# A change to a kernel

A Trainium2 kernel in Tile for eight cores. Each change is traced through the code before it is run; then its result is given, and at the end why.

## The inputs

From the reference program:

~~~python
kernel_name = 'mk_seq_preln_d1_jaxref_r8_6ce528'
_drawn_inputs = setup_float32
def setup_float32(seed: int=0):
    np.random.seed(seed)
    _w = jnp.asarray
    def _L0_attn_setup():
        import jax, jax.numpy as jnp
        import numpy as np
        key = jax.random.key(0)
        ks = jax.random.split(key, 5)
        B, S, D = (1, 512, 256)
        H, Dh = (16, 128)
        scale = 1.0 / np.sqrt(D).astype(np.float32)
        return {'x': jax.random.normal(ks[0], (B, S, D), dtype=jnp.float32), 'W_K': jax.random.normal(ks[1], (H, Dh, D), dtype=jnp.float32) * scale, 'W_Q': jax.random.normal(ks[2], (H, Dh, D), dtype=jnp.float32) * scale, 'W_V': jax.random.normal(ks[3], (H, Dh, D), dtype=jnp.float32) * scale, 'W_O': jax.random.normal(ks[4], (D, H * Dh), dtype=jnp.float32) * scale}
    _L0_attn_in = _L0_attn_setup()
    def _L0_ffn_setup():
        import jax, jax.numpy as jnp
        import numpy as np
        EPS = 1e-08
        def _quantize(w):
            gamma = jnp.mean(jnp.abs(w))
            return jnp.clip(jnp.round(w / (gamma + EPS)), -1.0, 1.0)
        def _bitlinear(x, w):
            return jnp.matmul(x, _quantize(w).T)
        key = jax.random.key(0)
        k1, k2, k3, k4 = jax.random.split(key, 4)
        d, h = (256, 704)
        x = jax.random.normal(k1, (4, 256, d), dtype=jnp.float32)
        w1 = jax.random.normal(k2, (h, d), dtype=jnp.float32)
        w2 = jax.random.normal(k3, (h, d), dtype=jnp.float32)
        w3 = jax.random.normal(k4, (d, h), dtype=jnp.float32)
        return {'x': x, 'w1': w1, 'w2': w2, 'w3': w3}
    _L0_ffn_in = _L0_ffn_setup()
    _d = {'L0_attn_x': _L0_attn_in['x'], 'L0_attn_W_K': _L0_attn_in['W_K'], 'L0_attn_W_Q': _L0_attn_in['W_Q'], 'L0_attn_W_V': _L0_attn_in['W_V'], 'L0_attn_W_O': _L0_attn_in['W_O'], 'L0_ffn_w1': _L0_ffn_in['w1'], 'L0_ffn_w2': _L0_ffn_in['w2'], 'L0_ffn_w3': _L0_ffn_in['w3']}
    _x0 = _d['L0_attn_x']
    _d['L0_attn_x'] = jax.random.normal(jax.random.fold_in(jax.random.key(0), 1), (4, 1024, 256), dtype=_x0.dtype)
    del _x0
    return _d
def setup_float32(seed=0):
    import zlib
    import numpy as np
    out = dict(_drawn_inputs(seed))
    spreads = {}
    factors = {}
    for name, (base, spread) in spreads.items():
        noise = np.random.default_rng([zlib.crc32(name.encode()), seed]).standard_normal(out[name].shape)
        drawn = base * np.exp(spread * noise) if base else spread * noise
        out[name] = jnp.asarray(drawn.astype(out[name].dtype))
    for name, factor in factors.items():
        out[name] = (out[name] * factor).astype(out[name].dtype)
    return out
def setup_inputs():
    return {k: jnp.asarray(v).astype(jnp.bfloat16) for k, v in setup_float32(0).items()}
~~~

## The kernel

This version passes the check below.

~~~python
from concourse import mybir
import concourse.bass as bass
from concourse.libnrt import (
    PhysicalAddress,
    get_dma_mask_from_physical,
    logical_to_physical_core_id,
)
BF = mybir.dt.bfloat16
F32 = mybir.dt.float32
ACTF = mybir.ActivationFunctionType
OP = mybir.AluOpType
AX = mybir.AxisListType
POOL = mybir.EngineType.Pool
GROUP = [list(range(8))]
def input_shard_spec():
    return {
        "L0_attn_x": (("core_a", "core_b"), None, None),
        "L0_attn_W_K": ("hbm", None, None),
        "L0_attn_W_Q": ("hbm", None, None),
        "L0_attn_W_V": ("hbm", None, None),
        "L0_attn_W_O": (None, "hbm"),
    }
def route(arm, rank):
    logical = arm.logical - arm.logical % 8 + rank
    phys = logical_to_physical_core_id(logical, arm.node_id_4, trn_type="TRN2")
    pa = PhysicalAddress.from_phys(phys, node_id=arm.node_id_4)
    return pa.pnc, pa.rid, get_dma_mask_from_physical(arm.pa.phys, phys)
def bits(mask, n=16):
    out = 0
    for e in range(16):
        if mask >> e & 1 and n:
            out |= 1 << e
            n -= 1
    return out
def popcount(mask):
    return bin(mask).count("1")
class Plan:
    HOP = 0.18
    def __init__(self, psum):
        self.tasks, self.done, self.now = [], {}, 0.0
        self.free = dict(act=0.0, dve=0.0, pool=0.0)
        self.held = {k: [0.0] * n for k, n in psum.items()}
    def add(self, name, fn, pe=0.0, after=(), chain=(), psum=None, bufs=1):
        self.tasks.append((name, fn, pe, after, chain, psum, bufs))
    def ready(self, task):
        name, fn, pe, after, chain, psum, bufs = task
        if any(a not in self.done for a in after):
            return None
        at = max([self.done[a] for a in after], default=0.0)
        if psum:
            at = max(at, *self.held[psum][:bufs])
        return at
    def emit(self, task):
        name, fn, pe, after, chain, psum, bufs = task
        at = max(self.now, self.ready(task)) if pe else self.ready(task)
        if pe:
            self.now = at + pe
            at = self.now
        picks, first = [], None
        for step in chain:
            ends = {e: max(at + self.HOP, self.free.get(e, 0.0)) + us for e, us in step.items()}
            e = min(ends, key=ends.get)
            self.free[e] = at = ends[e]
            first = at if first is None else first
            if len(step) > 1:
                picks.append(e)
        if psum:
            self.held[psum] = self.held[psum][bufs:] + [first + self.HOP] * bufs
        self.done[name] = at + self.HOP
        fn(*picks)
    def run(self):
        while self.tasks:
            best = None
            for task in sorted(self.tasks, key=lambda t: t[2] > 0):
                at = self.ready(task)
                if at is None:
                    continue
                if at <= self.now:
                    best = (at, task)
                    break
                if best is None or at < best[0] - 1e-9:
                    best = (at, task)
            assert best, [t[0] for t in self.tasks]
            self.tasks.remove(best[1])
            self.emit(best[1])
def kernel(tc, ins, outs):
    nc = tc.nc
    x, wk, wq, wv, wo = (ins["L0_attn_" + k] for k in ("x", "W_K", "W_Q", "W_V", "W_O"))
    w1, w2, w3 = (ins["L0_ffn_" + k] for k in ("w1", "w2", "w3"))
    out = outs[0]
    H = 8
    HID = 704
    KO = [0, 128, 256, 384, 512, 576]
    PE = mybir.EngineType.PE
    DVE = mybir.EngineType.DVE
    ACT = mybir.EngineType.Activation
    SC = 1.0 / float(128.0) ** 0.5
    with (
        tc.sbuf_pool(name="const", bufs=1) as cp,
        tc.sbuf_pool(name="work", bufs=2) as wp,
        tc.sbuf_pool(name="probs", bufs=30) as pp,
        tc.psum_pool(name="ps_s", bufs=4) as ps_s,
        tc.psum_pool(name="ps_z", bufs=2) as ps_z,
        tc.psum_pool(name="ps_m", bufs=2) as ps_m,
    ):
        xs = cp.tile([128, 8, 256], BF, name="xs")
        xv = x[0].rearrange("(t p) d -> p t d", p=128)
        for i in range(4):
            eng = nc.sync if i % 2 == 0 else nc.scalar
            eng.dma_start(out=xs[:, 2 * i : 2 * i + 2, :], in_=xv[:, 2 * i : 2 * i + 2, :])
        wqT = cp.tile([128, 2, H * 128], BF, name="wqT")
        wkT = cp.tile([128, 2, H * 128], BF, name="wkT")
        wvT = cp.tile([128, 2, H * 128], BF, name="wvT")
        woT = cp.tile([128, H, 256], BF, name="woT")
        w1T = cp.tile([128, 2, HID], BF, name="w1T")
        w2T = cp.tile([128, 2, HID], BF, name="w2T")
        w3T = cp.tile([128, 6, 256], BF, name="w3T")
        for src, dst in ((wq, wqT), (wk, wkT), (wv, wvT)):
            nc.sync.dma_start(out=dst[:], in_=src.rearrange("h p d -> (h p) d"), transpose=True)
        nc.sync.dma_start(out=w1T[:], in_=w1[:, :], transpose=True)
        nc.sync.dma_start(out=w2T[:], in_=w2[:, :], transpose=True)
        nc.sync.dma_start(out=w3T[:, 0:5, :], in_=w3[:, 0:640], transpose=True)
        nc.sync.dma_start(out=w3T[:, 5, :], in_=w3[:, 576:704], transpose=True)
        nc.sync.dma_start(out=woT[:], in_=wo[:, :], transpose=True)
        par_s = nc.sync.partition_id() % 2
        par_pe = []
        xo = cp.tile([128, 4, 256], BF, name="xo")
        xmv = x[0].rearrange("(c h p) d -> h p c d", h=2, p=128)
        nc.sync.dma_start(
            out=xo[:], in_=xmv[bass.ds(1 - par_s, 1), :, :, :].rearrange("o p c d -> (o p) c d")
        )
        ident = cp.tile([128, 128], BF, name="ident")
        nc.gpsimd.memset(ident[:], 1.0)
        nc.gpsimd.affine_select(
            out=ident[:], in_=ident[:], pattern=[[-1, 128]], compare_op=OP.is_equal,
            fill=0.0, base=0, channel_multiplier=1,
        )
        tri = cp.tile([128, 2, 128], BF, name="tri")
        nc.gpsimd.memset(tri[:], 1.0)
        nc.gpsimd.affine_select(
            out=tri[:], in_=tri[:], pattern=[[0, 2], [1, 128]], compare_op=OP.is_ge, fill=0.0, base=0,
            channel_multiplier=-1,
        )
        ones_f = cp.tile([128, 128], F32, name="ones_f")
        nc.vector.memset(ones_f[:], 1.0)
        epsc = cp.tile([128, 1], F32, name="epsc")
        nc.vector.memset(epsc[:], 1e-5)
        mhalf = cp.tile([128, 2], F32, name="mhalf")
        nc.vector.memset(mhalf[:], -0.5)
        warm = cp.tile([128, 512], BF, name="warm")
        nc.vector.memset(warm[:], 0.5)
        qk = cp.tile([128, H, 2, 1024], BF, name="qk")
        V = cp.tile([128, 8, H, 130], BF, name="V")
        nc.gpsimd.memset(V[:, :, :, 128:130], 1.0)
        xT = cp.tile([128, 2, 1024], BF, name="xT")
        xh = cp.tile([128, 8, 256], BF, name="xh")
        gat = cp.tile([128, 4, 8, 256], BF, name="gat")
        recv = cp.tile([128, 4, 256], F32, name="recv")
        send = cp.tile([128, 4, 256], F32, name="send")
        def heat(n):
            p = ps_z.tile([128, 512], F32, name="heat", tag="z")
            for _ in range(n):
                nc.tensor.matmul(p[:], warm[:, 0:128], warm[:], start=True, stop=True)
        late = []
        def stats_of(a):
            st = wp.tile([128, 6], F32, name="st", tag="st", bufs=8)
            nc.vector.bn_stats(st[:], a)
            return st[:]
        def stats(src, dst):
            sts = [wp.tile([128, 6], F32, name="st", tag="st", bufs=8) for _ in src]
            for st, a in zip(sts, src):
                nc.vector.bn_stats(st[:], a)
            for st, b in zip(sts, dst):
                nc.vector.bn_aggr(b, st[:])
        def normalize(dst, src, mv, rs):
            nc.vector.tensor_scalar(
                out=dst, in0=src, scalar1=mv[:, 0:1], scalar2=rs, op0=OP.subtract, op1=OP.mult
            )
        mv1 = cp.tile([128, 8, 2], F32, name="mv1")
        ve1 = cp.tile([128, 8], F32, name="ve1")
        rs1 = cp.tile([128, 8], F32, name="rs1")
        nb1 = cp.tile([128, 8], F32, name="nb1")
        def ln_stats(i):
            ts = range(2 * i, 2 * i + 2)
            stats([xs[:, t, :] for t in ts], [mv1[:, t, :] for t in ts])
        def ln_pow(i):
            sl = slice(2 * i, 2 * i + 2)
            nc.vector.tensor_scalar(out=ve1[:, sl], in0=mv1[:, sl, 1], scalar1=1e-5, scalar2=None, op0=OP.add)
            nc.gpsimd.tensor_tensor(out=rs1[:, sl], in0=ve1[:, sl], in1=mhalf[:], op=OP.pow)
        def ln_sqrt(i):
            sl = slice(2 * i, 2 * i + 2)
            nc.scalar.activation(ve1[:, sl], mv1[:, sl, 1], ACTF.Sqrt, bias=epsc[:])
        def ln_rec(i):
            sl = slice(2 * i, 2 * i + 2)
            nc.vector.reciprocal(rs1[:, sl], ve1[:, sl])
        def ln_apply(i):
            t = 2 * i + 1
            if i >= 2:
                for t in (2 * i, 2 * i + 1):
                    normalize(xh[:, t, :], xs[:, t, :], mv1[:, t, :], rs1[:, t : t + 1])
                return
            nc.vector.scalar_tensor_tensor(
                out=nb1[:, t : t + 1], in0=mv1[:, t, 0:1], scalar=-1.0, in1=rs1[:, t : t + 1], op0=OP.mult,
                op1=OP.mult,
            )
            nc.scalar.activation(
                xh[:, t, :], xs[:, t, :], ACTF.Identity, scale=rs1[:, t : t + 1], bias=nb1[:, t : t + 1]
            )
            t = 2 * i
            normalize(xh[:, t, :], xs[:, t, :], mv1[:, t, :], rs1[:, t : t + 1])
        def ln_transpose(i, eng="dve"):
            pt = ps_m.tile([128, 2, 2, 128], BF, name="pt", tag="m")
            for t in range(2):
                for c in range(2):
                    nc.tensor.transpose(pt[:, c, t, :], xh[:, 2 * i + t, c * 128 : c * 128 + 128], ident[:])
            evac(eng, xT[:, :, 256 * i : 256 * i + 256].rearrange("p c (t q) -> p c t q", t=2), pt[:])
        def evac(eng, o, i):
            if eng == "act":
                nc.scalar.copy(o, i)
            else:
                nc.vector.tensor_copy(o, i)
        early = {}
        def proj_half(p, h, i):
            ts = slice(256 * i, 256 * i + 256)
            for c in range(2):
                nc.tensor.matmul(
                    p[:, ts], wqT[:, c, h * 128 : h * 128 + 128], xT[:, c, ts], start=c == 0, stop=c == 1
                )
        def proj_early(h):
            early[h, 0, 0] = ps_s.tile([128, 512], F32, name="p", tag="s")
            proj_half(early[h, 0, 0], h, 0)
        def proj_qk(h, w, half, eng):
            ts, hs = slice(512 * half, 512 * half + 512), slice(h * 128, h * 128 + 128)
            if (h, w, half) in early:
                p = early[h, w, half]
                proj_half(p, h, 1)
            else:
                p = ps_s.tile([128, 512], F32, name="p", tag="s")
                for c in range(2):
                    nc.tensor.matmul(p[:], (wqT, wkT)[w][:, c, hs], xT[:, c, ts], start=c == 0, stop=c == 1)
            evac(eng, qk[:, h, w, ts], p[:])
            if (h, w, half) == PAR_AT:
                par_pe.append(nc.tensor.partition_id() % 2)
        PAR_AT = (3, 0, 0)
        def proj_v(t, g, eng):
            p = ps_s.tile([128, 512], F32, name="p", tag="s")
            for c in range(2):
                nc.tensor.matmul(
                    p[:], xT[:, c, t * 128 : t * 128 + 128], wvT[:, c, g * 512 : g * 512 + 512],
                    start=c == 0, stop=c == 1,
                )
            evac(eng, V[:, t, g * 4 : g * 4 + 4, 0:128], p[:].rearrange("p (h e) -> p h e", h=4))
        rz = cp.tile([128, 4, H, 2, 1], F32, name="rz")
        zTs = [cp.tile([128, H, 256], BF, name=f"zT{c}") for c in range(4)]
        where = {}
        znorm = {}
        def scores(c, h, g, eng=None):
            q0, j0 = c * 256, 2 * g
            w = 384 if g == c else 512
            s = ps_s.tile([128, 512], F32, name="s", tag="s")
            e = pp.tile([128, 512], BF, name="e", tag="e")
            for i in range(2):
                skip = 128 if g == c and i else 0
                nc.tensor.matmul(
                    s[:, 256 * i : 256 * i + 256 - skip],
                    qk[:, h, 1, (j0 + i) * 128 : (j0 + i) * 128 + 128],
                    qk[:, h, 0, q0 + skip : q0 + 256], start=True, stop=True,
                )
                where[c, h, j0 + i] = (e, 256 * i, q0 + skip)
            nc.scalar.activation(e[:, 0:w], s[:, 0:w], ACTF.Exp, scale=SC)
            if g == c:
                d = e[:].rearrange("p (i q) -> p i q", i=2)[:, :, 0:128]
                if eng == "pool":
                    nc.gpsimd.affine_select(
                        out=d, in_=d, pattern=[[0, 2], [1, 128]], compare_op=OP.is_ge, fill=0.0, base=0,
                        channel_multiplier=-1,
                    )
                else:
                    nc.vector.tensor_tensor(out=d, in0=d, in1=tri[:], op=OP.mult)
        def values(c, h):
            q0 = c * 256
            if h % 2 == 0:
                znorm[c, h // 2] = wp.tile([128, 2, 2, 128], BF, name="zn", tag="zn", bufs=3)
            zn = znorm[c, h // 2]
            z = ps_z.tile([128, 2, 130], F32, name="z", tag="z")
            for t in range(2):
                n = 2 * c + t + 1
                for j in range(n):
                    e, off, qs = where[c, h, j]
                    o = off + q0 + t * 128 - qs
                    nc.tensor.matmul(
                        z[:, t, 0:129], e[:, o : o + 128], V[:, j, h, 0:129], start=j == 0, stop=j == n - 1
                    )
            nc.vector.reciprocal(rz[:, c, h, :, :], z[:, :, 128:129])
            nc.vector.tensor_tensor(
                out=zn[:, h % 2, :, :], in0=z[:, :, 0:128], in1=rz[:, c, h, :, :].to_broadcast([128, 2, 128]),
                op=OP.mult,
            )
        def flip(c, hp, eng, heads=(0, 1)):
            zn = znorm[c, hp]
            n = len(heads)
            pool, tag = (ps_s, "s") if n == 1 else (ps_m, "m")
            pt = pool.tile([128, n, 2, 128], BF, name="pt", tag=tag)
            for i, hh in enumerate(heads):
                for t in range(2):
                    nc.tensor.transpose(pt[:, i, t, :], zn[:, hh, t, :], ident[:])
            h = 2 * hp + heads[0]
            evac(eng, zTs[c][:, h : h + n, :], pt[:].rearrange("p a t q -> p a (t q)"))
        rows = {}
        def out_rows(c, w, heads=range(H)):
            off = (par_pe[0] if w else 1 - par_pe[0]) * 128
            if heads[0] == 0:
                rows[c, w] = ps_m.tile([128, 256], F32, name="po", tag="m")
            for h in heads:
                nc.tensor.matmul(
                    rows[c, w][:], zTs[c][:, h, bass.ds(off, 128)], woT[:, h, :], start=h == 0, stop=h == H - 1
                )
        def out_theirs(c, first=0):
            out_rows(c, 0, range(first, H))
            nc.vector.tensor_tensor(out=send[:, c, :], in0=rows[c, 0][:], in1=xo[:, c, :], op=OP.add)
        mine = {}
        def out_mine(c, first=0):
            out_rows(c, 1, range(first, H))
            if c < 3:
                mine[c] = cp.tile([128, 256], F32, name=f"mine{c}")
                nc.vector.tensor_copy(mine[c][:], rows[c, 1][:])
            else:
                mine[c] = rows[c, 1]
        sums = cp.tile([128, 4], F32, name="sums")
        nc.vector.memset(sums[:], 0.0)
        wviews = [w[:].rearrange("p c n -> p (c n)") for w in (w1T, w2T, w3T)]
        th = cp.tile([128, 2, 3], F32, name="th")
        junk = cp.tile([128, 6 * 256], BF, name="junk")
        def quant_scale(i, eng):
            v = (wviews[0], wviews[1], wviews[2][:, 0:1280], wviews[2][64:128, 1280:1536])[i]
            p, n = v.shape
            acc = sums[128 - p : 128, i : i + 1]
            if eng == "act":
                nc.scalar.activation(junk[128 - p : 128, 0:n], v, ACTF.Abs, accum_out=acc)
            else:
                nc.vector.reduce_sum(out=acc, in_=v, axis=AX.X, apply_absolute_value=True)
        def quant_join():
            nc.vector.tensor_tensor(out=sums[:, 2:3], in0=sums[:, 2:3], in1=sums[:, 3:4], op=OP.add)
        def quant_total():
            tot = ps_m.tile([128, 3], F32, name="tot", tag="m")
            nc.tensor.matmul(tot[:], ones_f[:], sums[:, 0:3], start=True, stop=True)
            for i, sgn in enumerate((0.5, -0.5)):
                nc.vector.tensor_scalar(
                    out=th[:, i, :], in0=tot[:], scalar1=sgn / (HID * 256.0), scalar2=sgn * 1e-8,
                    op0=OP.mult, op1=OP.add,
                )
        low = [cp.tile([128, 6 * 256], BF, name=f"low{i}") for i in range(3)]
        def quant_low(i):
            v = wviews[i]
            nc.vector.tensor_scalar(
                out=low[i][:, 0 : v.shape[1]], in0=v, scalar1=th[:, 1, i : i + 1], scalar2=None, op0=OP.is_lt
            )
        def quant_high(i):
            v = wviews[i]
            nc.vector.tensor_scalar(out=v, in0=v, scalar1=th[:, 0, i : i + 1], scalar2=None, op0=OP.is_gt)
        def quant_sub(i, k, eng):
            v = wviews[i]
            n = v.shape[1] // 2
            sl = slice(k * n, k * n + n)
            (nc.gpsimd if eng == "pool" else nc.vector).tensor_tensor(
                out=v[:, sl], in0=v[:, sl], in1=low[i][:, sl], op=OP.subtract
            )
        ff = {}
        def ffn_stats(c):
            x1 = wp.tile([128, 256], F32, name="x1", tag="x1")
            nc.vector.tensor_tensor(out=x1[:], in0=mine[c][:], in1=recv[:, c, :], op=OP.add)
            mv = wp.tile([128, 2], F32, name="mv", tag="mv")
            rs = wp.tile([128, 1], F32, name="rs", tag="rs")
            stats([x1[:]], [mv[:]])
            ve = wp.tile([128, 1], F32, name="ve", tag="ve")
            nc.vector.tensor_scalar(out=ve[:], in0=mv[:, 1:2], scalar1=1e-5, scalar2=None, op0=OP.add)
            nc.gpsimd.tensor_tensor(out=rs[:], in0=ve[:], in1=mhalf[:, 0:1], op=OP.pow)
            ff[c] = [x1, mv, rs]
        def ffn_norm(c):
            x1, mv, rs = ff[c]
            xn = wp.tile([128, 256], BF, name="xn", tag="xn")
            normalize(xn[:], x1[:], mv, rs[:])
            ff[c] = [x1, xn]
        def ffn_flip(c):
            xn = ff[c][1]
            pt = ps_m.tile([128, 2, 128], BF, name="pt2", tag="m")
            for d in range(2):
                nc.tensor.transpose(pt[:, d, :], xn[:, d * 128 : d * 128 + 128], ident[:])
            xnT = wp.tile([128, 2, 128], BF, name="xnT", tag="xnT")
            nc.vector.tensor_copy(xnT[:], pt[:])
            ff[c].append(xnT)
        def ffn_up(c, half):
            ffn_mm(c, half)
            ffn_gate(c, half)
        def ffn_mm(c, half):
            xnT = ff[c][2]
            if half == 0:
                ff[c].append(wp.tile([128, 6, 128], BF, name="hid", tag="hid"))
                ff[c].append(wp.tile([128, 6, 128], BF, name="sg", tag="sg"))
            sg = ff[c][4]
            n = 2 if half else 4
            hp = [ps_s.tile([128, 4, 128], F32, name=f"hp{i}", tag="s") for i in range(2)]
            for dst, wT in zip(hp, (w1T, w2T)):
                for k in range(n):
                    o = KO[4 * half + k]
                    for d in range(2):
                        nc.tensor.matmul(
                            dst[:, k, :], wT[:, d, o : o + 128], xnT[:, d, :], start=d == 0, stop=d == 1
                        )
            hs = slice(4 * half, 4 * half + n)
            nc.scalar.activation(sg[:, hs, :], hp[0][:, 0:n, :], ACTF.Tanh, scale=0.5)
            ups[c, half] = hp[1]
        ups = {}
        def ffn_gate(c, half):
            hid, sg = ff[c][3:5]
            n = 2 if half else 4
            hs = slice(4 * half, 4 * half + n)
            nc.vector.scalar_tensor_tensor(
                out=hid[:, hs, :], in0=sg[:, hs, :], scalar=1.0, in1=ups[c, half][:, 0:n, :], op0=OP.add, op1=OP.mult
            )
        def ffn_down(c):
            ffn_sum(c)
            ffn_out(c)
        def ffn_sum(c):
            x1, hid = ff[c][0], ff[c][3]
            y = ps_m.tile([128, 256], F32, name="y", tag="m")
            for k in range(6):
                nc.tensor.matmul(y[:], hid[:, k, :], w3T[:, k, :], start=k == 0, stop=k == 5)
            ff[c].append(y)
        def ffn_out(c):
            x1, y = ff[c][0], ff[c][-1]
            nc.vector.scalar_tensor_tensor(
                out=gat[:, c, 0, :], in0=y[:], scalar=0.5, in1=x1[:], op0=OP.mult, op1=OP.add
            )
        fine = cp.tile([128, 4 * H * 2], F32, name="fine")
        okc = cp.tile([128, 1], F32, name="okc")
        okall = cp.tile([128, 8, 1], F32, name="okall")
        badi = cp.tile([1, 1], mybir.dt.int32, name="badi")
        def count_fine():
            v = rz[:].rearrange("p c h t o -> p (c h t o)")
            nc.vector.tensor_scalar(out=fine[:], in0=v, scalar1=1e-12, scalar2=None, op0=OP.is_ge)
            nc.vector.scalar_tensor_tensor(
                out=fine[:], in0=v, scalar=1e12, in1=fine[:], op0=OP.is_le, op1=OP.mult
            )
            nc.vector.reduce_sum(out=okc[:], in_=fine[:], axis=AX.X)
        def count_bad():
            tot = ps_m.tile([128, 8], F32, name="okt", tag="m")
            nc.tensor.matmul(tot[:], ones_f[:], okall[:].rearrange("p r o -> p (r o)"), start=True, stop=True)
            got = cp.tile([1, 1], F32, name="got")
            nc.vector.reduce_sum(out=got[:], in_=tot[0:1, :], axis=AX.X)
            nc.vector.tensor_scalar(
                out=badi[:], in0=got[:], scalar1=-1.0, scalar2=8.0 * 128 * 64, op0=OP.mult, op1=OP.add
            )
        def exact(h, t):
            n = 128 * (t + 1)
            sc = wp.tile([128, 1024], F32, name="sc", tag="sc", bufs=1)
            for k in range(0, n, 512):
                m = min(n, k + 512)
                s = ps_s.tile([128, 512], F32, name="s", tag="s")
                nc.tensor.matmul(
                    s[:, 0 : m - k], qk[:, h, 0, t * 128 : t * 128 + 128], qk[:, h, 1, k:m], start=True, stop=True
                )
                nc.vector.tensor_copy(sc[:, k:m], s[:, 0 : m - k])
            nc.gpsimd.affine_select(
                out=sc[:, n - 128 : n], in_=sc[:, n - 128 : n], pattern=[[-1, 128]],
                compare_op=OP.is_ge, fill=-1e10, base=0, channel_multiplier=1,
            )
            top = wp.tile([128, 1], F32, name="top", tag="top")
            nc.vector.reduce_max(out=top[:], in_=sc[:, 0:n], axis=AX.X)
            nc.vector.tensor_scalar(out=top[:], in0=top[:], scalar1=-SC, scalar2=None, op0=OP.mult)
            e = wp.tile([128, 1024], BF, name="ex", tag="ex", bufs=1)
            nc.scalar.activation(e[:, 0:n], sc[:, 0:n], ACTF.Exp, scale=SC, bias=top[:])
            eT = wp.tile([128, 1024], BF, name="eT", tag="eT", bufs=1)
            z = ps_z.tile([128, 2, 130], F32, name="z", tag="z")
            for j in range(t + 1):
                pt = ps_m.tile([128, 128], BF, name="pe", tag="m")
                nc.tensor.transpose(pt[:], e[:, j * 128 : j * 128 + 128], ident[:])
                nc.vector.tensor_copy(eT[:, j * 128 : j * 128 + 128], pt[:])
            for j in range(t + 1):
                nc.tensor.matmul(
                    z[:, 0, 0:129], eT[:, j * 128 : j * 128 + 128], V[:, j, h, 0:129], start=j == 0, stop=j == t
                )
            nc.vector.reciprocal(top[:], z[:, 0, 128:129])
            zn = wp.tile([128, 128], BF, name="zx", tag="zx")
            nc.vector.tensor_scalar(out=zn[:], in0=z[:, 0, 0:128], scalar1=top[:], scalar2=None, op0=OP.mult)
            pt = ps_m.tile([128, 128], BF, name="pe", tag="m")
            nc.tensor.transpose(pt[:], zn[:], ident[:])
            nc.vector.tensor_copy(zTs[t // 2][:, h, t % 2 * 128 : t % 2 * 128 + 128], pt[:])
        ov = out.rearrange("b (c h p) d -> b c p h d", h=2, p=128)
        line = []
        def send_exchange(c, arm):
            pid, rid, mask = route(arm, (arm.logical % 8) ^ 1)
            line[0].remote_dma(
                recv[:, c, :], send[:, c, :], remote_sem=line[1][c],
                pid=pid, routing_id=rid, dma_engine_mask=bits(mask),
            )
            line[0].wait_inc(line[1][c], popcount(bits(mask)), acquire=[recv[:, c, :]])
        def send_gather(c, arm):
            me = arm.logical % 8
            sets = line[2][c]
            if me:
                pid, rid, mask = route(arm, 0)
                line[0].remote_dma(
                    gat[:, c, me, :], gat[:, c, 0, :], remote_sem=sets[me * len(sets) // 8],
                    pid=pid, routing_id=rid, dma_engine_mask=bits(mask),
                )
            else:
                need = [0] * len(sets)
                for r in range(1, 8):
                    logical = arm.logical - arm.logical % 8
                    src = logical_to_physical_core_id(logical + r, arm.node_id_4, trn_type="TRN2")
                    need[r * len(sets) // 8] += popcount(bits(get_dma_mask_from_physical(src, arm.pa.phys)))
                w = 8 // len(sets)
                for k, n in enumerate(need):
                    line[0].wait_inc(sets[k], n, acquire=[gat[:, c, w * k : w * k + w, :]])
        def talk(xc, gc):
            for arm in tc.SwitchCoreId([POOL]):
                if xc is not None:
                    send_exchange(xc, arm)
                if gc is not None:
                    send_gather(gc, arm)
            if gc is not None:
                for b in range(4):
                    (nc.scalar if b % 2 and gc == 3 else nc.sync).dma_start(
                        out=ov[b, gc], in_=gat[:, gc, 2 * b : 2 * b + 2, :]
                    )
        with tc.manual_schedule(engines={PE, DVE, ACT, POOL}):
            heat(9)
            ln_stats(0)
            ln_sqrt(0)
            for t in (2, 3):
                bn = stats_of(xs[:, t, :])
                late.append((mv1[:, t, :], bn))
            ln_rec(0)
            ln_apply(0)
            for dst, bn in late:
                nc.vector.bn_aggr(dst, bn)
            ln_sqrt(1)
            ln_rec(1)
            ln_apply(1)
            nc.scalar.activation(epsc[:], mhalf[:, 0:1], ACTF.Exp)
            ln_transpose(0)
            heat(3)
            ln_transpose(1)
            for h in range(3):
                proj_early(h)
            ln_stats(2)
            ln_pow(2)
            ln_stats(3)
            ln_pow(3)
            ln_apply(2)
            ln_apply(3)
            nc.gpsimd.memset(gat[:, :, 1:8, :].bitcast(F32), 0.0)
        plan = Plan(dict(s=4, z=2, m=2))
        F = lambda f, *a: (lambda *picks: f(*a, *picks))
        OUT = dict(dve=0.593, act=0.478)
        def p_qk(h, half):
            for w in range(2):
                plan.add(
                    f"qk{w}{h}{half}", F(proj_qk, h, w, half), 0.263 if (h, w, half) in early else 0.526, [f"x{half}", f"w{w}"], [OUT], "s"
                )
        def p_v(t, g):
            plan.add(f"v{t}{g}", F(proj_v, t, g), 0.526, [f"x{t // 4}", "w2"], [OUT], "s")
        def p_attn(c, h):
            for g in range(c, -1, -1):
                n = 384 if g == c else 512
                chain = [dict(act=0.051 + 0.833e-3 * n)]
                if g == c:
                    chain.append(dict(pool=0.4, dve=0.25))
                plan.add(
                    f"s{c}{h}{g}", F(scores, c, h, g), n / 1950,
                    [f"qk0{h}{c // 2}", f"qk1{h}{c // 2}"] + [f"qk1{h}0"], chain, "s",
                )
            plan.add(
                f"z{c}{h}", F(values, c, h), 0.066 * (4 * c + 3),
                (["u20"] if (c, h) == (3, 7) else []) + [f"s{c}{h}{g}" for g in range(c + 1)] + [f"v{t}{h // 4}" for t in range(2 * c + 2)],
                [dict(dve=0.2), dict(dve=0.335)], "z",
            )
            if (c, h // 2) == (3, 3):
                plan.add(
                    f"f33{'ab'[h % 2]}", lambda eng: flip(c, 3, eng, (h % 2,)), 0.132,
                    [f"z{c}{h}", "o0" if h % 2 else "z37"], [dict(dve=0.2, act=0.27)], "s",
                )
            elif h % 2:
                plan.add(
                    f"f{c}{h // 2}", F(flip, c, h // 2), 0.264, [f"z{c}{h - 1}", f"z{c}{h}"],
                    [dict(dve=0.331, act=0.478)], "m",
                )
        def p_out(c, gc=None):
            flips = [f"f{c}{k}" for k in range(4)]
            plan.add(f"t{c}", F(out_theirs, c), 1.05, flips + ["wo"], [dict(dve=0.335)], "m")
            plan.add(f"e{c}", F(talk, c, gc), 0, [f"t{c}"] + ([f"d{gc}"] if gc is not None else []), [dict(pool=1.0)])
            plan.add(f"m{c}", F(out_mine, c), 1.05, flips + ["wo"], [dict(dve=0.335)], "m")
        def p_norm(c):
            plan.add(
                f"r{c}", F(ffn_stats, c), 0, [f"e{c}", f"m{c}"],
                [dict(dve=0.335), dict(dve=0.335), dict(dve=0.08), dict(dve=0.08), dict(pool=0.6)],
            )
            plan.add(f"n{c}", F(ffn_norm, c), 0, [f"r{c}"], [dict(dve=0.33)])
            plan.add(f"b{c}", F(ffn_flip, c), 0.132, [f"n{c}"], [dict(dve=0.25)], "m")
        def p_ffn(c):
            for half in range(2):
                plan.add(
                    f"u{c}{half}", F(ffn_up, c, half), 0.54 if half else 1.06, [f"b{c}", "q0", "q1"],
                    [dict(act=0.27 if half else 0.48), dict(dve=0.33 if half else 0.6)], "s", 2,
                )
            plan.add(
                f"d{c}", F(ffn_down, c), 0.79, [f"u{c}0", f"u{c}1", "q2"],
                [dict(dve=0.335)], "m",
            )
        def p_scale():
            for i in range(4):
                us = dict(act=1.35, dve=1.55) if i < 3 else dict(act=0.36, dve=0.335)
                plan.add(f"a{i}", F(quant_scale, i), 0, ["ffw", f"z1{3 + i}"], [us])
            plan.add("az", lambda: nc.vector.memset(w3T[0:64, 5, :], 0.0), 0, ["a3"], [dict(dve=0.1)])
            plan.add("aj", quant_join, 0, [f"a{i}" for i in range(4)], [dict(dve=0.07)])
            plan.add("th", F(quant_total), 0.1, ["aj"], [dict(dve=0.4)], "m")
        def p_quant(i):
            plan.add(f"l{i}", F(quant_low, i), 0, ["th", f"z2{2 * i}"], [dict(dve=0.56)])
            plan.add(f"h{i}", F(quant_high, i), 0, [f"l{i}", f"z2{2 * i + 1}"], [dict(dve=0.56)])
            for k in range(2):
                plan.add(f"s{i}{k}", F(quant_sub, i, k), 0, [f"h{i}"], [dict(pool=1.6, dve=0.5)])
            plan.add(f"q{i}", lambda: None, 0, [f"s{i}{k}" for k in range(2)])
        with tc.manual_schedule(engines={PE, DVE, ACT}):
            with tc.collective(
                replica_groups=GROUP, shared_outs=[recv[:], gat[:], okall[:]], sems=10
            ) as cc:
                line[:] = cc, cc.sems[0:4], [[g] for g in cc.sems[4:7]] + [cc.sems[7:9]]
                plan.done.update(x0=0.0, x2=3.3, w0=0.0, w1=1.4, w2=3.4, ffw=14.0, wo=20.0)
                p_qk(0, 0)
                p_qk(1, 0)
                plan.free.update(dve=3.3, act=0.0, pool=6.0)
                for t in range(4):
                    p_v(t, 0)
                p_qk(2, 0)
                p_qk(3, 0)
                for i in (2, 3):
                    plan.add(f"lt{i}", F(ln_transpose, i), 0.264, ["x2"], [dict(dve=0.331, act=0.478)], "m")
                plan.add("x1", lambda: None, 0, ["lt2", "lt3"])
                for h in range(4):
                    p_attn(0, h)
                    p_attn(1, h)
                for t in range(4):
                    p_v(t, 1)
                for h in range(4, 8):
                    p_qk(h, 0)
                for h in range(4, 8):
                    p_attn(0, h)
                    p_attn(1, h)
                for t in range(4, 8):
                    p_v(t, 0)
                for h in range(4):
                    p_qk(h, 1)
                p_scale()
                p_attn(2, 0)
                p_attn(2, 1)
                p_out(0)
                p_quant(0)
                p_attn(2, 2)
                p_attn(2, 3)
                p_out(1)
                p_quant(1)
                for t in range(4, 8):
                    p_v(t, 1)
                for h in range(4, 8):
                    p_qk(h, 1)
                p_norm(0)
                p_quant(2)
                p_attn(2, 4)
                p_attn(2, 5)
                p_norm(1)
                p_ffn(0)
                p_attn(2, 6)
                p_attn(2, 7)
                p_ffn(1)
                p_attn(3, 0)
                p_attn(3, 1)
                p_out(2, 0)
                for h in range(2, 5):
                    p_attn(3, h)
                plan.add("g1", F(talk, None, 1), 0, ["e2"], [dict(pool=3.0)])
                p_norm(2)
                for h in range(5, 8):
                    p_attn(3, h)
                plan.add(
                    "o0", F(out_rows, 3, 0, range(6)), 0.79, ["f30", "f31", "f32", "b2", "d1", "z37", "f33a"], [dict(none=0)], "m"
                )
                plan.add(
                    "u20", F(ffn_up, 2, 0), 1.06, ["b2", "z35"], [dict(act=0.48), dict(dve=0.6)], "s", 2
                )
                plan.run()
                out_theirs(3, 6)
                talk(3, None)
                out_mine(3)
                ffn_mm(2, 1)
                heat(4)
                ffn_stats(3)
                ffn_gate(2, 1)
                ffn_norm(3)
                ffn_sum(2)
                ffn_flip(3)
                ffn_out(2)
                talk(None, 2)
                count_fine()
                ffn_up(3, 0)
                ffn_up(3, 1)
                ffn_down(3)
                cc.remote_dma_broadcast_einops(
                    okall[:], okc[:], remote_sem=cc.sems[9], repeat="R p f -> S p R f"
                )
                cc.wait_inc(cc.sems[9], 16, acquire=[okall[:]])
                count_bad()
                talk(None, 3)
        bad = nc.values_load(badi[0:1, 0:1], min_val=0, max_val=8 * 128 * 64)
        with tc.If(bad > 0):
            for t in range(8):
                for h in range(H):
                    exact(h, t)
            with tc.collective(replica_groups=GROUP, shared_outs=[recv[:], gat[:]], sems=9) as cc:
                line[:] = cc, cc.sems[0:4], [[g] for g in cc.sems[4:7]] + [cc.sems[7:9]]
                for c in range(4):
                    out_theirs(c)
                    talk(c, None)
                    out_mine(c)
                    ffn_stats(c)
                    ffn_norm(c)
                    ffn_flip(c)
                    ffn_up(c, 0)
                    ffn_up(c, 1)
                    ffn_down(c)
                    talk(None, c)
~~~

## The check

Each version is built for the chip and then run in the instruction-level simulator with its race detector on. The run must end, and the outputs must be finite and agree with the reference within bounds. A version can fail by a data race, a semaphore race, a deadlock, NaN or inf, wrong values, a read of memory that it has not written, or a refusal by the build. The simulator fills memory that was never written with NaN and refuses most reads of bytes that still belong to an earlier tile. Tile gives a tile its slot at its first write; tiles of one tag take their slots in the order in which the code first writes them, while other ready work may be reordered; a deadlock over slots is found when the kernel is built. The race detector takes semaphore waits and drains, with what follows from them, as order. Queue order serves between TensorE's matmuls and transposes, except in the row-tile case below; on another engine it does not order a compute instruction's write after an earlier compute instruction's read, whatever the distance. It also counts as data races, when nothing orders them, two engines on one PSUM bank and 32-partition quadrant, reads included; two matmuls from different row tiles of one tiling mode into one bank and quadrant; and two Pool instructions in which different Q7 cores both read or both write the same 16 partitions, the cores being counted from each operand's start partition. A wait on an engine's compute instruction covers its earlier compute instructions. Most reads of SBUF or PSUM bytes last written under another tensor's name are refused, padding included.

## Change 1, to the kernel above

~~~diff
--- before.py
+++ after.py
@@ -367,7 +367,7 @@
             )
         ff = {}
         def ffn_stats(c):
-            x1 = wp.tile([128, 256], F32, name="x1", tag="x1")
+            x1 = wp.tile([128, 256], F32, name="x1", tag="x1", bufs=4)
             nc.vector.tensor_tensor(out=x1[:], in0=mine[c][:], in1=recv[:, c, :], op=OP.add)
             mv = wp.tile([128, 2], F32, name="mv", tag="mv")
             rs = wp.tile([128, 1], F32, name="rs", tag="rs")
@@ -395,7 +395,7 @@
         def ffn_mm(c, half):
             xnT = ff[c][2]
             if half == 0:
-                ff[c].append(wp.tile([128, 6, 128], BF, name="hid", tag="hid"))
+                ff[c].append(wp.tile([128, 6, 128], BF, name="hid", tag="hid", bufs=4))
                 ff[c].append(wp.tile([128, 6, 128], BF, name="sg", tag="sg"))
             sg = ff[c][4]
             n = 2 if half else 4
@@ -604,10 +604,8 @@
                     f"u{c}{half}", F(ffn_up, c, half), 0.54 if half else 1.06, [f"b{c}", "q0", "q1"],
                     [dict(act=0.27 if half else 0.48), dict(dve=0.33 if half else 0.6)], "s", 2,
                 )
-            plan.add(
-                f"d{c}", F(ffn_down, c), 0.79, [f"u{c}0", f"u{c}1", "q2"],
-                [dict(dve=0.335)], "m",
-            )
+            if c == 0:
+                plan.add("d0", F(ffn_down, 0), 0.79, ["u00", "u01", "q2"], [dict(dve=0.335)], "m")
         def p_scale():
             for i in range(4):
                 us = dict(act=1.35, dve=1.55) if i < 3 else dict(act=0.36, dve=0.335)
@@ -678,12 +676,11 @@
                 p_out(2, 0)
                 for h in range(2, 5):
                     p_attn(3, h)
-                plan.add("g1", F(talk, None, 1), 0, ["e2"], [dict(pool=3.0)])
                 p_norm(2)
                 for h in range(5, 8):
                     p_attn(3, h)
                 plan.add(
-                    "o0", F(out_rows, 3, 0, range(6)), 0.79, ["f30", "f31", "f32", "b2", "d1", "z37", "f33a"], [dict(none=0)], "m"
+                    "o0", F(out_rows, 3, 0, range(6)), 0.79, ["f30", "f31", "f32", "b2", "z37", "f33a"], [dict(none=0)], "m"
                 )
                 plan.add(
                     "u20", F(ffn_up, 2, 0), 1.06, ["b2", "z35"], [dict(act=0.48), dict(dve=0.6)], "s", 2
@@ -692,10 +689,13 @@
                 out_theirs(3, 6)
                 talk(3, None)
                 out_mine(3)
+                ffn_sum(1)
                 ffn_mm(2, 1)
-                heat(4)
+                heat(1)
                 ffn_stats(3)
                 ffn_gate(2, 1)
+                ffn_out(1)
+                talk(None, 1)
                 ffn_norm(3)
                 ffn_sum(2)
                 ffn_flip(3)
~~~

### Trace

1. Hunks in order. (a) `x1` in `ffn_stats` gets `bufs=4`. (b) `hid` in `ffn_mm` gets `bufs=4`; `sg` keeps 2. (c) `p_ffn` adds a `d` task only for c = 0. (d) `g1`, the planned `talk(None, 1)`, is gone; `o0` drops its dependency on `d1`. (e) After the plan, `ffn_sum(1)` follows `out_mine(3)`, `heat(4)` becomes `heat(1)`, and `ffn_out(1)` with `talk(None, 1)` follow `ffn_gate(2, 1)`. Touched: tags `x1`, `hid`, `m`, `z`; semaphore `cc.sems[5]`; `gat[:, 1]`.

2. Space. `x1` is 256 × 4 = 1024 bytes, so two more slots add 2048; `hid` is 6·128·2 = 1536, adding 3072. Const pool: xs 4096, wq/wk/wv 12288, woT 4096, w1T+w2T 5632, w3T 3072, xo 2048, ident+tri+ones_f 1280, warm 1024, qk 32768, V 16640, xT+xh 8192, gat 16384, recv+send 8192, zTs 16384, mine 3072, junk+low 12288, rz+fine 512, small ones about 416: about 148384. Probs 30·1024 = 30720. Work: st 256, zn 3072, x1 4096, hid 6144, sg 3072, xn+xnT 2048, sc 4096, ex+eT 4096, zx 512, small ones 256: 27648. Total about 206752 bytes. The Trainium skill's SBUF page gives about 208 KiB usable, 212992 bytes. About 6 KiB remain.

3. Does anything still name the removed tasks? `d1` was named by `o0` only, and that entry is edited. `e2` names `d0` (`p_out(2, 0)`), which exists. `g1` is in no `after` list. `f33b` needs `o0` and `z37`; `o0` needs `f33a`, which needs `z36` and `z37`; `z37` needs `u20`, which needs `b2` and `z35`. No cycle, so the assertion in `run` holds.

4. Are the producers of `ffn_sum(1)` all emitted? `plan.run()` empties the list, so `u10` and `u11` have written hid of c = 1, blocks 0-3 and 4-5. `w3T` must be quantized: `q2` is needed by `d0`, and is a plan task anyway. `ff[1]` is then `[x1, xn, xnT, hid, sg]`; index 3 is `hid`, and `y` is appended as the sixth, so `ff[c][-1]` in `ffn_out(1)` is that y. Indices agree.

5. Could `u20` now run before quantization or upset `sg`? `u20` needs `b2`, hence `r2`, `e2`, `d0`, hence `q0`, `q1`, `q2`. If `u10` came after it, `sg` would still rotate: sg0 is finished by `d0`, leaving one slot each for c = 1 and c = 2. sg of c = 3 comes after both c = 1 gates and, in the tail, after `ffn_gate(2, 1)`.

6. Lifetimes. x1 of c = 1 must survive until `ffn_out(1)`, while `ffn_stats(3)` on the same DVE queue writes x1 of c = 3 earlier. Two slots would have x1 of c = 3 waiting for c = 1's release behind it in the queue. With four slots, c = 0..3 have one each. hid of c = 1 lives until `ffn_sum(1)`, while `u20` writes hid of c = 2 before that; four slots hold all. In the `If` branch the fifth tile takes a slot whose readers are all earlier.

7. PSUM tag `m`, two slots. At the tail `rows[3, 0]` is held from `o0` to the send addition in `out_theirs(3, 6)`. `out_mine(3)` takes the other slot for `rows[3, 1]`, which `mine[3]` keeps until the addition in `ffn_stats(3)`. y of c = 1 is the third: it waits for the send addition, already ahead on DVE. Next are y of c = 2 and `pt2` of c = 3. One needs `rows[3, 1]` freed by `ffn_stats(3)`, the other y of c = 1 freed by `ffn_out(1)`.

8. Is there a PE–DVE cycle? PE: rows30, rows31, y1, `ffn_mm(2,1)`, heat, y2, `pt2`. DVE: send, stats(3), gate(2,1), out(1), norm(3), copy of `pt2`, out(2). stats(3) needs rows31 and the exchange; gate needs `ffn_mm(2,1)` and its Tanh; out(1) needs y1; all precede y2 on PE. y2 needs slots freed by stats(3) or out(1), and neither needs y2. `pt2` waits for norm(3), which follows out(1). The queues advance.

9. Without `d1`, can `o0` hold a slot while other `m` tasks remain? `b2` covers t2, m2 and d0; `b1` is the only one not forced. It would use the other slot and its DVE copy follows at once. The open accumulation keeps its own bank, so interleaved matmuls do not clear its bits; the Trainium skill's PSUM page makes that clearing per 2 KiB bank.

10. Communication. The Pool sequence becomes e0, e1, e2 with g0, e3, g1, g2, broadcast, g3 on every core. Rank 0 waits in g1 for seven senders. A sender's `ffn_out(1)` follows its `ffn_stats(3)`, which needs its partner's exchange 3. Rank 0 issues its own exchange 3 before its g1, since g1 reads `gat[:, 1, 0, :]` written after stats(3), which needs `recv[:, 3]`. Rank 1 is therefore never stranded.

11. Pool is not in this manual schedule. Could the `pow` of `ffn_stats(3)` land behind talk(1)? Then `ffn_norm(3)` waits for talk(1), which needs out(1), before norm on DVE. On rank 0 it would also wait for the peers' sends, which likewise depend on nothing after their out(1). Slow, not circular.

12. Semaphore `sems[5]`: g1 has one set, waited for once with the sum of the masks' popcounts, and only g1 increments it. The `acquire` over `gat[:, 1, 0:8, :]` comes before the output DMAs in `talk`, and peers write lanes 1..7 that the Pool memset cleared ahead of the collective. `ffn_out(1)` writes lane 0 and the remote DMA reads it afterwards, an order Tile derives.

13. `heat(1)` writes one tile in tag `z` after the z37 consumers; its result is never read, and only timing changes.

14. Weighing: every place closes. The riskiest new access is y of c = 1 held in tag `m` across `ffn_stats(3)` until `ffn_out(1)`; `ffn_out(1)` standing before `ffn_norm(3)` on DVE frees it in time, and `bufs=4` on `x1` removes the other wait. Remaining doubt is SBUF headroom. A pass is forecast.

Verdict before the run: it passes the check (chance of passing: 87 in 100).

### Result

The version passed the check.

## Why change 1 passed

A near version deadlocked:

~~~text
concourse.bass_interp.DeadlockException: Deadlock detected!
Tile x1_6287 (needed by I-6288, InstTensorTensor from kernel.py::371) is waiting for a slot of tag 'x1' (without tag= or offset=, a tile's tag is its name) of pool 'work' (bufs=2); all of that tag's slots are held by x1_3003, x1_4927.
Tile y_6818 (needed by I-6819, InstMatmult from kernel.py::428) is waiting for a slot of tag 'm' of pool 'ps_m' (bufs=2); all of that tag's slots are held by po_6258, y_6267.
If the tiles on a line above must be live at the same time, raise bufs= for their tag or give some of them another tag.
[cut]
~~~

From that version to this one:

~~~diff
--- before.py
+++ after.py
@@ -368,5 +368,5 @@
         ff = {}
         def ffn_stats(c):
-            x1 = wp.tile([128, 256], F32, name="x1", tag="x1")
+            x1 = wp.tile([128, 256], F32, name="x1", tag="x1", bufs=4)
             nc.vector.tensor_tensor(out=x1[:], in0=mine[c][:], in1=recv[:, c, :], op=OP.add)
             mv = wp.tile([128, 2], F32, name="mv", tag="mv")
@@ -396,5 +396,5 @@
             xnT = ff[c][2]
             if half == 0:
-                ff[c].append(wp.tile([128, 6, 128], BF, name="hid", tag="hid"))
+                ff[c].append(wp.tile([128, 6, 128], BF, name="hid", tag="hid", bufs=4))
                 ff[c].append(wp.tile([128, 6, 128], BF, name="sg", tag="sg"))
             sg = ff[c][4]
~~~

The place most likely to break is the third-chunk tail, where `ffn_out(1)` now runs late. It reads x1 of chunk 1, and `ffn_out(2)` reads x1 of chunk 2, but `ffn_stats(3)` stands ahead of both on the vector queue and first writes x1 of chunk 3. Under `tc.manual_schedule(engines={PE, DVE, ACT})` that order is kept. With `tag="x1", bufs=4` chunks 0 to 3 have a slot each, so the write needs no release.

The near version had `bufs=2`. Its message shows `x1_6287` (the `tensor_tensor` I-6288) waiting while `x1_3003` and `x1_4927` hold both slots; by the code these are chunks 1 and 2, since chunk 0's x1 is spent in `d0`. Neither can be released before the addition that waits for them. The second line follows from the first: `y_6818` (chunk 2) waits on `po_6258`, which only `ffn_stats(3)` frees, and `y_6267` (chunk 1), which only `ffn_out(1)` frees.

The unchanged kernel ran `d1` before the tail, so one x1 slot was free. The rule, a slot wait against a fixed queue order, comes from the message and the code. The `hid` hunk is not named in the printed part of the message, and by the code two slots would serve there; that variant was not run.

On a chip. No chip run of this version is shown, and a pass in the simulator leaves that open.

The trace in hindsight. The forecast was right. Step 6 decided it: two slots "would have x1 of c = 3 waiting for c = 1's release behind it in the queue", exactly the near version's message. Steps 7 and 8 placed the `m` slots correctly.

Step 9 is false in "`b1` is the only one not forced": without `d1`, `o0` also no longer depends on `f10` to `f13`, `t1` and `m1`, which with `b1` makes seven tasks of tag `m`. Step 10 is false in "Rank 0 waits in g1 for seven senders", and step 11 in "it would also wait for the peers' sends": `wait_inc` by default holds no engine; later accesses to `gat[:, 1]` wait.

The space sum of 206752 bytes recounts correctly, and the pass settles the headroom doubt.

To carry over. When a consumer is moved later in a manually ordered queue, count for each tile it reads, at each first write of that tag ahead of the consumer, how many tiles of the tag are not yet released, the new one included, and compare with `bufs`.
